# A change to a kernel

A Trainium2 kernel in raw Bass. Each change is traced through the code before it is run; then its result is given, and at the end why.

## The inputs

The reference program's inputs, by name, type and shape:

~~~text
dense_ctx: float32 [512, 16]
ids: int32 [512, 32]
tbl_0: float32 [1000, 64]
tbl_1: float32 [1250, 64]
tbl_2: float32 [1250, 64]
tbl_3: float32 [1250, 64]
tbl_4: float32 [1000, 64]
tbl_5: float32 [1250, 64]
tbl_6: float32 [125000, 64]
tbl_7: float32 [12500, 64]
tbl_8: float32 [1250, 64]
tbl_9: float32 [1000, 64]
tbl_10: float32 [12500, 64]
tbl_11: float32 [1250, 64]
tbl_12: float32 [1000, 64]
tbl_13: float32 [1000, 64]
tbl_14: float32 [1250, 64]
tbl_15: float32 [1250, 64]
tbl_16: float32 [1000, 64]
tbl_17: float32 [1250, 64]
tbl_18: float32 [1250, 64]
tbl_19: float32 [1250, 64]
tbl_20: float32 [1250, 64]
tbl_21: float32 [1000, 64]
tbl_22: float32 [1250, 64]
tbl_23: float32 [125000, 64]
tbl_24: float32 [12500, 64]
tbl_25: float32 [125000, 64]
tbl_26: float32 [1250, 64]
tbl_27: float32 [1000, 64]
tbl_28: float32 [1250, 64]
tbl_29: float32 [1250, 64]
tbl_30: float32 [1250, 64]
tbl_31: float32 [1250, 64]
W_top1: float32 [512, 512]
b_top1: float32 [512]
W_top2: float32 [512, 256]
b_top2: float32 [256]
W_top3: float32 [256, 1]
L0_rec_kernel: float32 [64, 496, 64]
~~~

## The kernel

This version passes the check below.

~~~python
from contextlib import ExitStack
import numpy as np
import concourse.bass as bass
from concourse import mybir
ALU = mybir.AluOpType
ACT = mybir.ActivationFunctionType
F32 = mybir.dt.float32
F32R = mybir.dt.float32r
I32 = mybir.dt.int32
B, F, E = 512, 32, 64
D1, D2, DENSE = 512, 256, 16
P = 128
BT = B // P
NC = F // 2
NPAIR = F * (F - 1) // 2
ZT = (NPAIR + DENSE) // P
CHUNK_UNITS = 4
CHUNK_BLOCKS = 2 * CHUNK_UNITS
CHUNK = CHUNK_BLOCKS * P
K_SLOTS = 3
SLOTS = 3
PROD_SLOTS = 6
SPLIT_SLOTS = 2
X_SLOTS = 6
SEL_AT = 31
def pair_index(i, j):
    return i * (2 * F - i - 1) // 2 + j - i - 1
def make_blocks():
    blocks = []
    for j in range(2, F):
        blocks += [(a, j) for a in range(j // 2)]
        if j % 4 == 3:
            blocks += [(j // 2 - 1, j - 2), (j // 2, j)]
    return [block for n in range(0, len(blocks), 2) for block in sorted(blocks[n:n + 2])]
def block_pairs(a, j):
    return [(i, j) for i in (2 * a, 2 * a + 1) if i < j]
def place_rows(blocks):
    room = [[32] * 4 for _ in range(ZT)]
    room[ZT - 1][3] -= DENSE
    tile, odd, places, rows = 0, None, [], np.full(NPAIR + DENSE, -1, np.int64)
    for a, j in blocks:
        pairs = block_pairs(a, j)
        if not any(room[tile]):
            tile += 1
        quad = int(np.argmax(room[tile])) if len(pairs) == 2 or odd is None else odd
        if len(pairs) == 1:
            odd = quad if odd is None else None
        full = 32 - (DENSE if (tile, quad) == (ZT - 1, 3) else 0)
        at = full - room[tile][quad]
        room[tile][quad] -= len(pairs)
        assert room[tile][quad] >= 0
        for k, (i, j) in enumerate(pairs):
            rows[tile * P + 32 * quad + at + k] = pair_index(i, j)
        places.append((tile, quad, at, at == 0, room[tile][quad] == 0))
    rows[rows < 0] = NPAIR + np.arange(DENSE)
    return places, rows
BLOCKS = make_blocks()
PLACES, Z_ROWS = place_rows(BLOCKS)
NU = len(BLOCKS) // 2
N_CHUNKS = NU // CHUNK_UNITS
Z_CLOSES = [max(n for n, p in enumerate(PLACES) if p[0] == t) for t in range(ZT)]
Z_SIGNALS = sorted(set(Z_CLOSES) | set(range(3, 2 * NU, 4)))
Z_ROWS_LAST = P - DENSE
ALONE_UNTIL = 12
GROUPS = [(f,) for f in range(1, ALONE_UNTIL)] + [(f, f + 1) for f in range(ALONE_UNTIL, F, 2)]
def group_of(f):
    return next(g for g, fields in enumerate(GROUPS) if f in fields)
def z_signal(block):
    return 1 + sum(n < block for n in Z_SIGNALS)
def make_steps():
    lat, first, row = 0.2, 5.0, 1.06
    unit_t, sum_t, turn_t, mult_t, klo_t, khi_t, pool_t = 0.88, 1.0, 0.43, 1.2, 1.15, 1.05, 2.4
    arrive = [first + row * BT * (f + 1) for f in range(F)]
    pool_free = arrive[-1]
    pe = act = dve = pool = 0.0
    steps, on_pool = [], []
    split_end, hl_turned, hl_out, xt_out, klo_end = [], [], [], [], []
    unit_end, mult_end, sums_end, slot_free = [], [], [], []
    hl_of = {f: g for g, fields in enumerate(GROUPS) for f in fields}
    def split(g):
        nonlocal act, dve
        free = hl_turned[g - SPLIT_SLOTS] if g >= SPLIT_SLOTS else 0.0
        act = max(act, arrive[GROUPS[g][-1]], free + lat) + 0.2 + 0.21 * len(GROUPS[g])
        dve = max(dve, act + lat) + 0.1 + 0.27 * len(GROUPS[g])
        split_end.append(dve)
        steps.append(("split", g))
    def ksplit(m):
        nonlocal act, dve, pool
        free = unit_end[CHUNK_UNITS * (m - K_SLOTS + 1) - 1] if m >= K_SLOTS else 0.0
        act = max(act, free + lat, 6.0 + 3 * m) + khi_t
        if act > pool_free:
            pool = max(pool, act + lat) + pool_t
            klo_end.append(pool)
            on_pool.append(m)
        else:
            dve = max(dve, act + lat) + klo_t
            klo_end.append(dve)
        steps.append(("ksplit", m))
    def slot():
        return slot_free[-SLOTS] + lat if len(slot_free) >= SLOTS else 0.0
    for m in range(K_SLOTS):
        ksplit(m)
    while len(sums_end) < NU // 2 - 1:
        options = []
        g, c, u, v = len(hl_out), len(xt_out), len(unit_end), len(sums_end)
        if g < len(split_end):
            options.append((max(pe, split_end[g] + lat, slot()), 0, "hl"))
        if c < NC:
            at = max(arrive[2 * c + 1], xt_out[-1] + lat if c else 0.0)
            options.append((max(pe, at), 1, "xt"))
        if u < NU:
            pair = BLOCKS[2 * u:2 * u + 2]
            groups = [hl_of[j] for _, j in pair]
            enough = u < PROD_SLOTS or len(sums_end) > (u - PROD_SLOTS) // 2
            if max(groups) < g and max(a for a, _ in pair) < c and enough:
                at = max(hl_out[k] for k in groups) + lat
                options.append((max(pe, at, slot(), klo_end[u // CHUNK_UNITS] + lat), 2, "unit"))
        if 2 * v + 2 <= u and v < NU // 2 - 1:
            options.append((max(pe, mult_end[2 * v + 1] + lat), 3, "sum"))
        soon = min(options)[0] if options else 1e9
        if len(split_end) < len(GROUPS):
            g = len(split_end)
            if arrive[GROUPS[g][-1]] <= soon and (g < SPLIT_SLOTS or g - SPLIT_SLOTS < len(hl_turned)):
                split(g)
                continue
        at, _, what = min(options)
        if what == "hl":
            g = len(hl_out)
            pe = at + turn_t * len(GROUPS[g])
            hl_turned.append(pe)
            act = max(act, pe + lat) + 0.15 + 0.43 * len(GROUPS[g])
            hl_out.append(act)
            slot_free.append(act)
            steps.append(("hl", g))
        if what == "xt":
            pe = at + turn_t
            act = max(act, pe + lat) + 0.58
            xt_out.append(act)
            steps.append(("xt", len(xt_out) - 1))
        if what == "unit":
            pe = at + unit_t
            unit_end.append(pe)
            dve = max(dve, pe + lat, xt_out[max(a for a, _ in pair)] + lat) + mult_t
            mult_end.append(dve)
            slot_free.append(dve)
            steps.append(("unit", u))
            m = (u + 1) // CHUNK_UNITS + K_SLOTS - 1
            if (u + 1) % CHUNK_UNITS == 0 and m < N_CHUNKS:
                ksplit(m)
        if what == "sum":
            pe = at + sum_t
            sums_end.append(pe)
            steps.append(("sum", v))
            for t in range(ZT - 1):
                if 4 * v <= Z_CLOSES[t] < 4 * v + 4:
                    act = max(act, pe + lat) + 0.6
                    pe = max(pe, act + lat)
    return steps, on_pool[0]
STEPS, POOL_FIRST = make_steps()
SLOT_USERS = [step for step in STEPS if step[0] in ("hl", "unit")]
SLOT_OF = {step: n % SLOTS for n, step in enumerate(SLOT_USERS)}
LAST_SLOT = SLOT_OF["unit", NU - 1]
TOWER_SLOTS = [(LAST_SLOT + 1) % SLOTS, (LAST_SLOT + 2) % SLOTS]
def selectors():
    s = np.zeros((P, 2, 64), np.float32)
    s[:E, :, SEL_AT] = 1
    s[E:, 0, SEL_AT + 1] = 1
    return s
def build(nc, ids, tables, kblocks, dense_t, w1, b1, w2, b2, w3, ident, sel, y):
    with ExitStack() as ctx:
        def sb(name, shape, dt=F32):
            return ctx.enter_context(nc.sbuf_tensor(name, shape, dt))
        def sem(name):
            return ctx.enter_context(nc.semaphore(name))
        ids_sb = sb("ids_sb", [P, F, BT], I32)
        ident_sb = sb("ident_sb", [P, P])
        sel_sb = sb("sel_sb", [P, 2, 64])
        x_nat = sb("x_nat", [P, X_SLOTS, BT, 2, E])
        x_parts = sb("x_parts", [P, SPLIT_SLOTS, BT, 2, 2, E], F32R)
        x_t = sb("x_t", [P, NC, B])
        x_hl = sb("x_hl", [P, F, B], F32R)
        k_raw = sb("k_raw", [P, K_SLOTS, CHUNK])
        k_hi = sb("k_hi", [P, K_SLOTS, CHUNK], F32R)
        k_lo = sb("k_lo", [P, K_SLOTS, CHUNK], F32R)
        prod = sb("prod", [P, PROD_SLOTS, 2, B])
        z_t = sb("z_t", [P, ZT, B])
        w1_sb = sb("w1_sb", [P, ZT, D1])
        w2_sb = sb("w2_sb", [P, D1 // P, D2])
        w3_sb = sb("w3_sb", [P, D2 // P])
        b1_sb = sb("b1_sb", [P, D1 // P])
        b2_sb = sb("b2_sb", [P, D2 // P])
        h1_t = k_raw[:, 0:2, :].rearrange("p s (n b) -> p (s n) b", b=B)
        h2_t = k_raw[:, 2, :].rearrange("p (n b) -> p n b", b=B)
        y_sb = sb("y_sb", [1, B])
        t_ps = ctx.enter_context(nc.psum_tensor("t_ps", [P, 2 * SLOTS, B], F32))
        z_ps = ctx.enter_context(nc.psum_tensor("z_ps", [P, B], F32))
        turn_ps = ctx.enter_context(nc.psum_tensor("turn_ps", [P, BT, P], F32))
        def h1_ps(n):
            return t_ps[:, 2 * TOWER_SLOTS[n // 2] + n % 2, :]
        def h2_ps(n):
            return t_ps[:, 2 * LAST_SLOT + n, :]
        ids_in = sem("ids_in")
        consts_in = sem("consts_in")
        tower_in = sem("tower_in")
        dense_in = sem("dense_in")
        gathered = [sem(f"gathered{f}") for f in range(F)]
        k_in = [sem(f"k_in{s}") for s in range(K_SLOTS)]
        x_hi_done = sem("x_hi_done")
        x_lo_done = sem("x_lo_done")
        hl_turned = sem("hl_turned")
        hl_out = sem("hl_out")
        xt_turned = sem("xt_turned")
        xt_out = sem("xt_out")
        k_hi_done = sem("k_hi_done")
        k_lo_dve = sem("k_lo_dve")
        k_lo_pool = sem("k_lo_pool")
        units_done = sem("units_done")
        prod_done = sem("prod_done")
        z_summed = sem("z_summed")
        z_out = sem("z_out")
        h1_ps_done = sem("h1_ps_done")
        h1_act = sem("h1_act")
        h1_dve = sem("h1_dve")
        h2_ps_done = sem("h2_ps_done")
        h2_act = sem("h2_act")
        h2_dve = sem("h2_dve")
        y_ps_done = sem("y_ps_done")
        y_done = sem("y_done")
        y_stored = sem("y_stored")
        block = ctx.enter_context(nc.Block())
        def wait_k_lo(eng, m):
            if m < POOL_FIRST:
                eng.wait_ge(k_lo_dve, m + 1)
            else:
                eng.wait_ge(k_lo_pool, m - POOL_FIRST + 1)
        def parts_of(g):
            first, n = GROUPS[g][0], len(GROUPS[g])
            parts = x_parts[:, g % SPLIT_SLOTS, :, 0:n, :, :]
            rows = x_nat[:, (first // 2) % X_SLOTS, :, first % 2:first % 2 + n, :]
            return parts, rows
        @block.sync
        def _(sp):
            sp.dma_start(ids_sb[:, :, :], ids).then_inc(ids_in, 16)
            sp.dma_start(ident_sb[:, :], ident).then_inc(consts_in, 16)
            sp.dma_start(sel_sb[:, :, :], sel).then_inc(consts_in, 16)
            for m in range(N_CHUNKS):
                s = m % K_SLOTS
                if m >= K_SLOTS:
                    wait_k_lo(sp, m - K_SLOTS)
                for half in range(2):
                    sp.dma_start(k_raw[half * E:(half + 1) * E, s, :],
                                 kblocks[:, m * CHUNK:(m + 1) * CHUNK]).then_inc(k_in[s], 16)
                if m == 2 * K_SLOTS:
                    sp.dma_start(w1_sb[:, :, :], w1).then_inc(tower_in, 16)
                    sp.dma_start(w2_sb[:, :, :], w2).then_inc(tower_in, 16)
                    sp.dma_start(w3_sb[:, :], w3).then_inc(tower_in, 16)
                    sp.dma_start(b1_sb[:, :], b1).then_inc(tower_in, 16)
                    sp.dma_start(b2_sb[:, :], b2).then_inc(tower_in, 16)
                    sp.dma_start(z_t[P - DENSE:P, ZT - 1, :], dense_t).then_inc(dense_in, 16)
            sp.wait_ge(y_done, 1)
            sp.dma_start(y, y_sb[:, :]).then_inc(y_stored, 16)
            sp.wait_ge(y_stored, 16)
        @block.gpsimd
        def _(pool):
            pool.wait_ge(ids_in, 16)
            for f in range(F):
                c = f // 2
                if f % 2 == 0 and c >= X_SLOTS:
                    old = 2 * (c - X_SLOTS) + 1
                    pool.wait_ge(x_lo_done, 1 + group_of(old))
                    pool.wait_ge(xt_turned, c - X_SLOTS + 1)
                for bt in range(BT):
                    pool.indirect_dma_start(
                        x_nat[:, c % X_SLOTS, bt, f % 2, :], None, tables[f],
                        bass.IndirectOffsetOnAxis(ap=ids_sb[:, f, bt:bt + 1], axis=0),
                    ).then_inc(gathered[f], 16)
            for m in range(POOL_FIRST, N_CHUNKS):
                s = m % K_SLOTS
                pool.wait_ge(k_hi_done, m + 1)
                pool.wait_ge(units_done, CHUNK_UNITS * (m - K_SLOTS + 1))
                nc.gpsimd.tensor_tensor(k_lo[:, s, :], k_raw[:, s, :], k_hi[:, s, :].bitcast(F32),
                                        ALU.subtract).then_inc(k_lo_pool, 1)
        @block.scalar
        def _(act):
            for what, n in STEPS:
                if what == "ksplit":
                    s = n % K_SLOTS
                    act.wait_ge(k_in[s], 32 * (n // K_SLOTS + 1))
                    if n >= K_SLOTS:
                        act.wait_ge(units_done, CHUNK_UNITS * (n - K_SLOTS + 1))
                    nc.scalar.activation(k_hi[:, s, :], k_raw[:, s, :], ACT.Copy).then_inc(k_hi_done, 1)
                if what == "split":
                    for f in GROUPS[n]:
                        act.wait_ge(gathered[f], 16 * BT)
                    if n >= SPLIT_SLOTS:
                        act.wait_ge(hl_turned, n - SPLIT_SLOTS + 1)
                    parts, rows = parts_of(n)
                    nc.scalar.activation(parts[:, :, :, 0, :], rows, ACT.Copy).then_inc(x_hi_done, 1)
                if what == "hl":
                    first, size, s = GROUPS[n][0], len(GROUPS[n]), SLOT_OF[what, n]
                    act.wait_ge(hl_turned, n + 1)
                    nc.scalar.activation(x_hl[:, first:first + size, :], t_ps[:, 2 * s:2 * s + size, :],
                                         ACT.Copy).then_inc(hl_out, 1)
                if what == "xt":
                    act.wait_ge(xt_turned, n + 1)
                    nc.scalar.activation(x_t[:, n, :], turn_ps[:, :, :].rearrange("p t b -> p (t b)"),
                                         ACT.Copy).then_inc(xt_out, 1)
                if what == "sum":
                    for t in range(ZT - 1):
                        if 4 * n <= Z_CLOSES[t] < 4 * n + 4:
                            act.wait_ge(z_summed, z_signal(Z_CLOSES[t]))
                            nc.scalar.activation(z_t[:, t, :], z_ps[:, :], ACT.Copy).then_inc(z_out, 1)
            act.wait_ge(z_summed, z_signal(Z_CLOSES[ZT - 1]))
            nc.scalar.activation(z_t[0:Z_ROWS_LAST, ZT - 1, :], z_ps[0:Z_ROWS_LAST, :],
                                 ACT.Copy).then_inc(z_out, 1)
            for n in range(0, D1 // P, 2):
                act.wait_ge(h1_ps_done, n + 1)
                act.wait_ge(tower_in, 16 * 5)
                nc.scalar.activation(h1_t[:, n, :], h1_ps(n), ACT.Relu,
                                     bias=b1_sb[:, n:n + 1]).then_inc(h1_act, 1)
            act.wait_ge(h2_ps_done, 1)
            nc.scalar.activation(h2_t[:, 0, :], h2_ps(0), ACT.Relu,
                                 bias=b2_sb[:, 0:1]).then_inc(h2_act, 1)
        @block.vector
        def _(dve):
            for what, n in STEPS:
                if what == "split":
                    dve.wait_ge(x_hi_done, n + 1)
                    parts, rows = parts_of(n)
                    nc.vector.tensor_tensor(parts[:, :, :, 1, :], rows, parts[:, :, :, 0, :].bitcast(F32),
                                            ALU.subtract).then_inc(x_lo_done, 1)
                if what == "ksplit" and n < POOL_FIRST:
                    s = n % K_SLOTS
                    dve.wait_ge(k_hi_done, n + 1)
                    if n >= K_SLOTS:
                        dve.wait_ge(units_done, CHUNK_UNITS * (n - K_SLOTS + 1))
                    nc.vector.tensor_tensor(k_lo[:, s, :], k_raw[:, s, :], k_hi[:, s, :].bitcast(F32),
                                            ALU.subtract).then_inc(k_lo_dve, 1)
                if what == "unit":
                    s, a, a2 = SLOT_OF[what, n], BLOCKS[2 * n][0], BLOCKS[2 * n + 1][0]
                    if a == a2:
                        by = x_t[:, a:a + 1, :].to_broadcast([P, 2, B])
                    else:
                        by = x_t[:, a:a2 + 1:a2 - a, :]
                    dve.wait_ge(units_done, n + 1)
                    dve.wait_ge(xt_out, max(a, a2) + 1)
                    if n >= PROD_SLOTS:
                        dve.wait_ge(z_summed, z_signal(2 * (n - PROD_SLOTS) + 1))
                    nc.vector.tensor_tensor(prod[:, n % PROD_SLOTS, :, :], t_ps[:, 2 * s:2 * s + 2, :],
                                            by, ALU.mult).then_inc(prod_done, 1)
            for k, n in enumerate(range(1, D1 // P, 2)):
                dve.wait_ge(h1_ps_done, n + 1)
                dve.wait_ge(tower_in, 16 * 5)
                nc.vector.tensor_scalar(h1_t[:, n, :], h1_ps(n), b1_sb[:, n:n + 1], 0.0,
                                        ALU.add, ALU.max).then_inc(h1_dve, 1)
            dve.wait_ge(h2_ps_done, 2)
            nc.vector.tensor_scalar(h2_t[:, 1, :], h2_ps(1), b2_sb[:, 1:2], 0.0,
                                    ALU.add, ALU.max).then_inc(h2_dve, 1)
            dve.wait_ge(y_ps_done, 1)
            nc.vector.tensor_copy(y_sb[:, :], z_ps[0:1, :]).then_inc(y_done, 1)
        @block.tensor
        def _(pe):
            def wait_slot(step):
                use = SLOT_USERS.index(step)
                if use >= SLOTS:
                    what, n = SLOT_USERS[use - SLOTS]
                    if what == "hl":
                        pe.wait_ge(hl_out, n + 1)
                    else:
                        pe.wait_ge(prod_done, n + 1)
                return SLOT_OF[step]
            def turn_hl(g):
                s = wait_slot(("hl", g))
                pe.wait_ge(x_lo_done, g + 1)
                parts, _ = parts_of(g)
                for k in range(len(GROUPS[g])):
                    for bt in range(BT):
                        last = nc.tensor.transpose(
                            t_ps[:, 2 * s + k, bt * P:(bt + 1) * P],
                            parts[:, bt, k, :, :].bitcast(F32).rearrange("p h e -> p (h e)"), ident_sb[:, :])
                last.then_inc(hl_turned, 1)
            def turn_xt(c):
                for f in (2 * c, 2 * c + 1):
                    pe.wait_ge(gathered[f], 16 * BT)
                if c:
                    pe.wait_ge(xt_out, c)
                for bt in range(BT):
                    last = nc.tensor.transpose(turn_ps[:, bt, :],
                                               x_nat[:, c % X_SLOTS, bt, :, :].rearrange("p a e -> p (a e)"),
                                               ident_sb[:, :])
                last.then_inc(xt_turned, 1)
            def products(u):
                s = wait_slot(("unit", u))
                m = u // CHUNK_UNITS
                if u % CHUNK_UNITS == 0:
                    wait_k_lo(pe, m)
                for q in range(2):
                    at = ((2 * u + q) % CHUNK_BLOCKS) * P
                    j = BLOCKS[2 * u + q][1]
                    pe.wait_ge(hl_out, group_of(j) + 1)
                    for k, part in enumerate((k_hi, k_lo)):
                        last = nc.tensor.matmul(t_ps[:, 2 * s + q, :], part[:, m % K_SLOTS, at:at + P],
                                                x_hl[:, j, :], start=(k == 0), stop=(k == 1))
                last.then_inc(units_done, 1)
            def sums(v):
                pe.wait_ge(prod_done, 2 * v + 2)
                for n in range(4 * v, 4 * v + 4):
                    tile, quad, at, first, final = PLACES[n]
                    lone = int(len(block_pairs(*BLOCKS[n])) == 1)
                    if tile and n == Z_CLOSES[tile - 1] + 1:
                        pe.wait_ge(z_out, tile)
                    last = nc.tensor.matmul(z_ps[32 * quad:32 * quad + 32, :],
                                            sel_sb[:, lone, SEL_AT - at:SEL_AT - at + 32],
                                            prod[:, (n // 2) % PROD_SLOTS, n % 2, :],
                                            start=first, stop=final)
                    if n in Z_SIGNALS:
                        last.then_inc(z_summed, 1)
            def tower1(t):
                pe.wait_ge(z_out, t + 1)
                for n in range(D1 // P):
                    last = nc.tensor.matmul(h1_ps(n), w1_sb[:, t, n * P:(n + 1) * P], z_t[:, t, :],
                                            start=(t == 0), stop=(t == ZT - 1))
                    if t == ZT - 1:
                        last.then_inc(h1_ps_done, 1)
            pe.wait_ge(consts_in, 32)
            for what, n in STEPS:
                if what == "hl":
                    turn_hl(n)
                if what == "xt":
                    turn_xt(n)
                if what == "unit":
                    products(n)
                if what == "sum":
                    sums(n)
            pe.wait_ge(tower_in, 16 * 5)
            pe.wait_ge(dense_in, 16)
            pe.wait_ge(prod_done, NU - 1)
            for t in range(ZT - 1):
                tower1(t)
            sums(NU // 2 - 1)
            tower1(ZT - 1)
            for t in range(D1 // P):
                if t % 2 == 0:
                    pe.wait_ge(h1_act, t // 2 + 1)
                else:
                    pe.wait_ge(h1_dve, t // 2 + 1)
                for n in range(D2 // P):
                    last = nc.tensor.matmul(h2_ps(n), w2_sb[:, t, n * P:(n + 1) * P],
                                            h1_t[:, t, :], start=(t == 0), stop=(t == D1 // P - 1))
                    if t == D1 // P - 1:
                        last.then_inc(h2_ps_done, 1)
            pe.wait_ge(h2_act, 1)
            nc.tensor.matmul(z_ps[0:1, :], w3_sb[:, 0:1], h2_t[:, 0, :], start=True, stop=False)
            pe.wait_ge(h2_dve, 1)
            nc.tensor.matmul(z_ps[0:1, :], w3_sb[:, 1:2], h2_t[:, 1, :], start=False,
                             stop=True).then_inc(y_ps_done, 1)
def lay_out(inputs):
    f32 = np.float32
    k = np.asarray(inputs["L0_rec_kernel"])
    blocks = np.zeros((E, 2 * NU, 2, E), f32)
    for n in range(2 * NU):
        for h, (i, j) in enumerate(block_pairs(*BLOCKS[n])):
            blocks[:, n, h, :] = k[:, pair_index(i, j), :]
    rows = lambda w, t: np.ascontiguousarray(w.reshape(t, P, -1).transpose(1, 0, 2))
    out = {
        "ids": np.ascontiguousarray(np.asarray(inputs["ids"]).reshape(BT, P, F).transpose(1, 2, 0)),
        "kblocks": blocks.reshape(E, 2 * NU * P),
        "dense_t": np.ascontiguousarray(np.asarray(inputs["dense_ctx"]).T),
        "w1": rows(np.asarray(inputs["W_top1"])[Z_ROWS], ZT),
        "b1": np.ascontiguousarray(np.asarray(inputs["b_top1"]).reshape(D1 // P, P).T),
        "w2": rows(np.asarray(inputs["W_top2"]), D1 // P),
        "b2": np.ascontiguousarray(np.asarray(inputs["b_top2"]).reshape(D2 // P, P).T),
        "w3": np.ascontiguousarray(np.asarray(inputs["W_top3"]).reshape(D2 // P, P).T),
        "ident": np.eye(P, dtype=f32),
        "sel": selectors(),
    }
    for f in range(F):
        out[f"tbl_{f}"] = np.ascontiguousarray(inputs[f"tbl_{f}"])
    return out
def kernel(**inputs):
    import concourse.bacc as bacc
    from concourse.bass_utils import run_bass_kernel_spmd
    arrays = lay_out(inputs)
    nc = bacc.Bacc("TRN2", target_bir_lowering=False, num_devices=1)
    ap = {name: nc.dram_tensor(name, a.shape, mybir.dt.from_np(a.dtype), kind="ExternalInput").ap()
          for name, a in arrays.items()}
    y = nc.dram_tensor("y", (1, B), F32, kind="ExternalOutput").ap()
    build(nc, ap["ids"], [ap[f"tbl_{f}"] for f in range(F)], ap["kblocks"], ap["dense_t"], ap["w1"],
          ap["b1"], ap["w2"], ap["b2"], ap["w3"], ap["ident"], ap["sel"], y)
    result = run_bass_kernel_spmd(nc, [arrays], core_ids=[0])
    return result.results[0]["y"].reshape(B, 1)
~~~

## The check

Each version is built for the chip and then run in the instruction-level simulator with its race detector on. The run must end, and the outputs must be finite and agree with the reference within bounds. A version can fail by a data race, a semaphore race, a deadlock, NaN or inf, wrong values, a read of memory that it has not written, or a refusal by the build. The simulator fills memory that was never written with NaN and refuses most reads of bytes that still belong to an earlier tile.

## Change 1, to the kernel above

~~~diff
--- before.py
+++ after.py
@@ -21,6 +21,7 @@
 SLOTS = 3
 PROD_SLOTS = 6
 SPLIT_SLOTS = 2
+MOVE_SLOTS = 2
 X_SLOTS = 6
 SEL_AT = 31
 def pair_index(i, j):
@@ -61,34 +62,36 @@
 Z_CLOSES = [max(n for n, p in enumerate(PLACES) if p[0] == t) for t in range(ZT)]
 Z_SIGNALS = sorted(set(Z_CLOSES) | set(range(3, 2 * NU, 4)))
 Z_ROWS_LAST = P - DENSE
-ALONE_UNTIL = 12
-GROUPS = [(f,) for f in range(1, ALONE_UNTIL)] + [(f, f + 1) for f in range(ALONE_UNTIL, F, 2)]
-def group_of(f):
-    return next(g for g, fields in enumerate(GROUPS) if f in fields)
+TURNED = range(1, 12)
+MOVED = range(TURNED.stop // 2, NC)
 def z_signal(block):
     return 1 + sum(n < block for n in Z_SIGNALS)
 def make_steps():
-    lat, first, row = 0.2, 5.0, 1.06
+    lat, row, arrival = 0.2, 1.06, 2.0
     unit_t, sum_t, turn_t, mult_t, klo_t, khi_t, pool_t = 0.88, 1.0, 0.43, 1.2, 1.15, 1.05, 2.4
-    arrive = [first + row * BT * (f + 1) for f in range(F)]
-    pool_free = arrive[-1]
-    pe = act = dve = pool = 0.0
+    pool_from = 75.0
+    pe = act = dve = 0.0
+    pool = 3.5
     steps, on_pool = [], []
-    split_end, hl_turned, hl_out, xt_out, klo_end = [], [], [], [], []
+    arrive, split_end, hl_turned, xt_out, xt_turned, klo_end = [], [], [], [], [], []
     unit_end, mult_end, sums_end, slot_free = [], [], [], []
-    hl_of = {f: g for g, fields in enumerate(GROUPS) for f in fields}
-    def split(g):
-        nonlocal act, dve
-        free = hl_turned[g - SPLIT_SLOTS] if g >= SPLIT_SLOTS else 0.0
-        act = max(act, arrive[GROUPS[g][-1]], free + lat) + 0.2 + 0.21 * len(GROUPS[g])
-        dve = max(dve, act + lat) + 0.1 + 0.27 * len(GROUPS[g])
-        split_end.append(dve)
-        steps.append(("split", g))
+    x_ready = {}
+    def gather():
+        nonlocal pool
+        f = len(arrive)
+        if f % 2 == 0 and f // 2 >= X_SLOTS:
+            pool = max(pool, xt_turned[f // 2 - X_SLOTS])
+        pool += row * BT
+        arrive.append(pool + arrival)
+        steps.append(("gather", f))
+    def can_gather():
+        c = len(arrive) // 2
+        return len(arrive) < F and (c < X_SLOTS or c - X_SLOTS < len(xt_turned))
     def ksplit(m):
         nonlocal act, dve, pool
         free = unit_end[CHUNK_UNITS * (m - K_SLOTS + 1) - 1] if m >= K_SLOTS else 0.0
         act = max(act, free + lat, 6.0 + 3 * m) + khi_t
-        if act > pool_free:
+        if act > pool_from:
             pool = max(pool, act + lat) + pool_t
             klo_end.append(pool)
             on_pool.append(m)
@@ -102,41 +105,52 @@
         ksplit(m)
     while len(sums_end) < NU // 2 - 1:
         options = []
-        g, c, u, v = len(hl_out), len(xt_out), len(unit_end), len(sums_end)
-        if g < len(split_end):
-            options.append((max(pe, split_end[g] + lat, slot()), 0, "hl"))
-        if c < NC:
+        f, c, u, v = len(hl_turned) + 1, len(xt_out), len(unit_end), len(sums_end)
+        if f <= len(split_end):
+            options.append((max(pe, split_end[f - 1] + lat, slot()), 0, "hl"))
+        if c < NC and 2 * c + 1 < len(arrive):
             at = max(arrive[2 * c + 1], xt_out[-1] + lat if c else 0.0)
             options.append((max(pe, at), 1, "xt"))
         if u < NU:
             pair = BLOCKS[2 * u:2 * u + 2]
-            groups = [hl_of[j] for _, j in pair]
             enough = u < PROD_SLOTS or len(sums_end) > (u - PROD_SLOTS) // 2
-            if max(groups) < g and max(a for a, _ in pair) < c and enough:
-                at = max(hl_out[k] for k in groups) + lat
+            if all(j in x_ready for _, j in pair) and max(a for a, _ in pair) < c and enough:
+                at = max(x_ready[j] for _, j in pair) + lat
                 options.append((max(pe, at, slot(), klo_end[u // CHUNK_UNITS] + lat), 2, "unit"))
         if 2 * v + 2 <= u and v < NU // 2 - 1:
             options.append((max(pe, mult_end[2 * v + 1] + lat), 3, "sum"))
         soon = min(options)[0] if options else 1e9
-        if len(split_end) < len(GROUPS):
-            g = len(split_end)
-            if arrive[GROUPS[g][-1]] <= soon and (g < SPLIT_SLOTS or g - SPLIT_SLOTS < len(hl_turned)):
-                split(g)
-                continue
+        if can_gather() and pool < soon + 1.0:
+            gather()
+            continue
+        f = len(split_end) + 1
+        if f in TURNED and f < len(arrive) and arrive[f] <= soon and f - 1 - SPLIT_SLOTS < len(hl_turned):
+            free = hl_turned[f - 1 - SPLIT_SLOTS] if f > SPLIT_SLOTS else 0.0
+            act = max(act, arrive[f], free + lat) + 0.41
+            dve = max(dve, act + lat) + 0.37
+            split_end.append(dve)
+            steps.append(("split", f))
+            continue
         at, _, what = min(options)
         if what == "hl":
-            g = len(hl_out)
-            pe = at + turn_t * len(GROUPS[g])
+            f = len(hl_turned) + 1
+            pe = at + turn_t
             hl_turned.append(pe)
-            act = max(act, pe + lat) + 0.15 + 0.43 * len(GROUPS[g])
-            hl_out.append(act)
+            act = max(act, pe + lat) + 0.58
+            x_ready[f] = act
             slot_free.append(act)
-            steps.append(("hl", g))
+            steps.append(("hl", f))
         if what == "xt":
             pe = at + turn_t
             act = max(act, pe + lat) + 0.58
+            xt_turned.append(pe)
             xt_out.append(act)
-            steps.append(("xt", len(xt_out) - 1))
+            steps.append(("xt", c))
+            if c in MOVED:
+                act += lat + 0.6
+                dve = max(dve, act + lat) + 0.65
+                x_ready[2 * c] = x_ready[2 * c + 1] = dve + 3.0
+                steps.append(("move", c))
         if what == "unit":
             pe = at + unit_t
             unit_end.append(pe)
@@ -151,16 +165,16 @@
             pe = at + sum_t
             sums_end.append(pe)
             steps.append(("sum", v))
-            for t in range(ZT - 1):
-                if 4 * v <= Z_CLOSES[t] < 4 * v + 4:
-                    act = max(act, pe + lat) + 0.6
-                    pe = max(pe, act + lat)
+            if any(4 * v <= z < 4 * v + 4 for z in Z_CLOSES[:ZT - 2]):
+                act = max(act, pe + lat) + 0.6
+                pe = max(pe, act + lat)
     return steps, on_pool[0]
 STEPS, POOL_FIRST = make_steps()
 SLOT_USERS = [step for step in STEPS if step[0] in ("hl", "unit")]
 SLOT_OF = {step: n % SLOTS for n, step in enumerate(SLOT_USERS)}
 LAST_SLOT = SLOT_OF["unit", NU - 1]
 TOWER_SLOTS = [(LAST_SLOT + 1) % SLOTS, (LAST_SLOT + 2) % SLOTS]
+TURN_BANK_TILE = ZT - 1
 def selectors():
     s = np.zeros((P, 2, 64), np.float32)
     s[:E, :, SEL_AT] = 1
@@ -176,9 +190,11 @@
         ident_sb = sb("ident_sb", [P, P])
         sel_sb = sb("sel_sb", [P, 2, 64])
         x_nat = sb("x_nat", [P, X_SLOTS, BT, 2, E])
-        x_parts = sb("x_parts", [P, SPLIT_SLOTS, BT, 2, 2, E], F32R)
+        x_parts = sb("x_parts", [P, SPLIT_SLOTS, BT, 2, E], F32R)
         x_t = sb("x_t", [P, NC, B])
         x_hl = sb("x_hl", [P, F, B], F32R)
+        move_hi = sb("move_hi", [P, MOVE_SLOTS, B], F32R)
+        move_lo = sb("move_lo", [P, MOVE_SLOTS, B], F32R)
         k_raw = sb("k_raw", [P, K_SLOTS, CHUNK])
         k_hi = sb("k_hi", [P, K_SLOTS, CHUNK], F32R)
         k_lo = sb("k_lo", [P, K_SLOTS, CHUNK], F32R)
@@ -211,6 +227,9 @@
         hl_out = sem("hl_out")
         xt_turned = sem("xt_turned")
         xt_out = sem("xt_out")
+        move_hi_done = sem("move_hi_done")
+        move_lo_done = sem("move_lo_done")
+        moved = [sem(f"moved{s}") for s in range(MOVE_SLOTS)]
         k_hi_done = sem("k_hi_done")
         k_lo_dve = sem("k_lo_dve")
         k_lo_pool = sem("k_lo_pool")
@@ -233,53 +252,71 @@
                 eng.wait_ge(k_lo_dve, m + 1)
             else:
                 eng.wait_ge(k_lo_pool, m - POOL_FIRST + 1)
-        def parts_of(g):
-            first, n = GROUPS[g][0], len(GROUPS[g])
-            parts = x_parts[:, g % SPLIT_SLOTS, :, 0:n, :, :]
-            rows = x_nat[:, (first // 2) % X_SLOTS, :, first % 2:first % 2 + n, :]
-            return parts, rows
+        def wait_moved(eng, c):
+            k = MOVED.index(c)
+            eng.wait_ge(moved[k % MOVE_SLOTS], 64 * (k // MOVE_SLOTS + 1))
+        def z_bank(t):
+            if t == TURN_BANK_TILE:
+                return turn_ps[:, :, :].rearrange("p t b -> p (t b)")
+            return z_ps[:, :]
         @block.sync
         def _(sp):
             sp.dma_start(ids_sb[:, :, :], ids).then_inc(ids_in, 16)
             sp.dma_start(ident_sb[:, :], ident).then_inc(consts_in, 16)
             sp.dma_start(sel_sb[:, :, :], sel).then_inc(consts_in, 16)
-            for m in range(N_CHUNKS):
+            def load_k(m):
                 s = m % K_SLOTS
                 if m >= K_SLOTS:
                     wait_k_lo(sp, m - K_SLOTS)
                 for half in range(2):
                     sp.dma_start(k_raw[half * E:(half + 1) * E, s, :],
                                  kblocks[:, m * CHUNK:(m + 1) * CHUNK]).then_inc(k_in[s], 16)
-                if m == 2 * K_SLOTS:
-                    sp.dma_start(w1_sb[:, :, :], w1).then_inc(tower_in, 16)
-                    sp.dma_start(w2_sb[:, :, :], w2).then_inc(tower_in, 16)
-                    sp.dma_start(w3_sb[:, :], w3).then_inc(tower_in, 16)
-                    sp.dma_start(b1_sb[:, :], b1).then_inc(tower_in, 16)
-                    sp.dma_start(b2_sb[:, :], b2).then_inc(tower_in, 16)
-                    sp.dma_start(z_t[P - DENSE:P, ZT - 1, :], dense_t).then_inc(dense_in, 16)
+            def load_tower():
+                sp.dma_start(w1_sb[:, :, :], w1).then_inc(tower_in, 16)
+                sp.dma_start(w2_sb[:, :, :], w2).then_inc(tower_in, 16)
+                sp.dma_start(w3_sb[:, :], w3).then_inc(tower_in, 16)
+                sp.dma_start(b1_sb[:, :], b1).then_inc(tower_in, 16)
+                sp.dma_start(b2_sb[:, :], b2).then_inc(tower_in, 16)
+                sp.dma_start(z_t[P - DENSE:P, ZT - 1, :], dense_t).then_inc(dense_in, 16)
+            for m in range(K_SLOTS):
+                load_k(m)
+            for what, n in STEPS:
+                if what == "ksplit" and n + K_SLOTS < N_CHUNKS:
+                    load_k(n + K_SLOTS)
+                if what == "ksplit" and n == 2 * K_SLOTS:
+                    load_tower()
+                if what == "move":
+                    s = MOVED.index(n) % MOVE_SLOTS
+                    sp.wait_ge(move_lo_done, MOVED.index(n) + 1)
+                    for parity in range(2):
+                        src = slice(parity * E, (parity + 1) * E)
+                        for dst, part in ((slice(0, E), move_hi), (slice(E, P), move_lo)):
+                            sp.dma_start(x_hl[dst, 2 * n + parity, :].bitcast(F32),
+                                         part[src, s, :].bitcast(F32)).then_inc(moved[s], 16)
             sp.wait_ge(y_done, 1)
             sp.dma_start(y, y_sb[:, :]).then_inc(y_stored, 16)
             sp.wait_ge(y_stored, 16)
         @block.gpsimd
         def _(pool):
             pool.wait_ge(ids_in, 16)
-            for f in range(F):
-                c = f // 2
-                if f % 2 == 0 and c >= X_SLOTS:
-                    old = 2 * (c - X_SLOTS) + 1
-                    pool.wait_ge(x_lo_done, 1 + group_of(old))
-                    pool.wait_ge(xt_turned, c - X_SLOTS + 1)
-                for bt in range(BT):
-                    pool.indirect_dma_start(
-                        x_nat[:, c % X_SLOTS, bt, f % 2, :], None, tables[f],
-                        bass.IndirectOffsetOnAxis(ap=ids_sb[:, f, bt:bt + 1], axis=0),
-                    ).then_inc(gathered[f], 16)
-            for m in range(POOL_FIRST, N_CHUNKS):
-                s = m % K_SLOTS
-                pool.wait_ge(k_hi_done, m + 1)
-                pool.wait_ge(units_done, CHUNK_UNITS * (m - K_SLOTS + 1))
-                nc.gpsimd.tensor_tensor(k_lo[:, s, :], k_raw[:, s, :], k_hi[:, s, :].bitcast(F32),
-                                        ALU.subtract).then_inc(k_lo_pool, 1)
+            for what, n in STEPS:
+                if what == "gather":
+                    f, c = n, n // 2
+                    if f % 2 == 0 and c >= X_SLOTS:
+                        pool.wait_ge(xt_turned, c - X_SLOTS + 1)
+                        if 2 * (c - X_SLOTS) + 1 in TURNED:
+                            pool.wait_ge(x_lo_done, 2 * (c - X_SLOTS) + 1)
+                    for bt in range(BT):
+                        pool.indirect_dma_start(
+                            x_nat[:, c % X_SLOTS, bt, f % 2, :], None, tables[f],
+                            bass.IndirectOffsetOnAxis(ap=ids_sb[:, f, bt:bt + 1], axis=0),
+                        ).then_inc(gathered[f], 16)
+                if what == "ksplit" and n >= POOL_FIRST:
+                    s = n % K_SLOTS
+                    pool.wait_ge(k_hi_done, n + 1)
+                    pool.wait_ge(units_done, CHUNK_UNITS * (n - K_SLOTS + 1))
+                    nc.gpsimd.tensor_tensor(k_lo[:, s, :], k_raw[:, s, :], k_hi[:, s, :].bitcast(F32),
+                                            ALU.subtract).then_inc(k_lo_pool, 1)
         @block.scalar
         def _(act):
             for what, n in STEPS:
@@ -290,28 +327,33 @@
                         act.wait_ge(units_done, CHUNK_UNITS * (n - K_SLOTS + 1))
                     nc.scalar.activation(k_hi[:, s, :], k_raw[:, s, :], ACT.Copy).then_inc(k_hi_done, 1)
                 if what == "split":
-                    for f in GROUPS[n]:
-                        act.wait_ge(gathered[f], 16 * BT)
-                    if n >= SPLIT_SLOTS:
-                        act.wait_ge(hl_turned, n - SPLIT_SLOTS + 1)
-                    parts, rows = parts_of(n)
-                    nc.scalar.activation(parts[:, :, :, 0, :], rows, ACT.Copy).then_inc(x_hi_done, 1)
+                    act.wait_ge(gathered[n], 16 * BT)
+                    if n > SPLIT_SLOTS:
+                        act.wait_ge(hl_turned, n - SPLIT_SLOTS)
+                    nc.scalar.activation(x_parts[:, n % SPLIT_SLOTS, :, 0, :],
+                                         x_nat[:, (n // 2) % X_SLOTS, :, n % 2, :],
+                                         ACT.Copy).then_inc(x_hi_done, 1)
                 if what == "hl":
-                    first, size, s = GROUPS[n][0], len(GROUPS[n]), SLOT_OF[what, n]
-                    act.wait_ge(hl_turned, n + 1)
-                    nc.scalar.activation(x_hl[:, first:first + size, :], t_ps[:, 2 * s:2 * s + size, :],
+                    act.wait_ge(hl_turned, n)
+                    nc.scalar.activation(x_hl[:, n, :], t_ps[:, 2 * SLOT_OF[what, n], :],
                                          ACT.Copy).then_inc(hl_out, 1)
                 if what == "xt":
                     act.wait_ge(xt_turned, n + 1)
                     nc.scalar.activation(x_t[:, n, :], turn_ps[:, :, :].rearrange("p t b -> p (t b)"),
                                          ACT.Copy).then_inc(xt_out, 1)
+                if what == "move":
+                    act.wait_ge(xt_out, n + 1)
+                    if n - MOVE_SLOTS in MOVED:
+                        wait_moved(act, n - MOVE_SLOTS)
+                    nc.scalar.activation(move_hi[:, MOVED.index(n) % MOVE_SLOTS, :], x_t[:, n, :],
+                                         ACT.Copy).then_inc(move_hi_done, 1)
                 if what == "sum":
                     for t in range(ZT - 1):
                         if 4 * n <= Z_CLOSES[t] < 4 * n + 4:
                             act.wait_ge(z_summed, z_signal(Z_CLOSES[t]))
-                            nc.scalar.activation(z_t[:, t, :], z_ps[:, :], ACT.Copy).then_inc(z_out, 1)
+                            nc.scalar.activation(z_t[:, t, :], z_bank(t), ACT.Copy).then_inc(z_out, 1)
             act.wait_ge(z_summed, z_signal(Z_CLOSES[ZT - 1]))
-            nc.scalar.activation(z_t[0:Z_ROWS_LAST, ZT - 1, :], z_ps[0:Z_ROWS_LAST, :],
+            nc.scalar.activation(z_t[0:Z_ROWS_LAST, ZT - 1, :], z_bank(ZT - 1)[0:Z_ROWS_LAST, :],
                                  ACT.Copy).then_inc(z_out, 1)
             for n in range(0, D1 // P, 2):
                 act.wait_ge(h1_ps_done, n + 1)
@@ -325,10 +367,16 @@
         def _(dve):
             for what, n in STEPS:
                 if what == "split":
-                    dve.wait_ge(x_hi_done, n + 1)
-                    parts, rows = parts_of(n)
-                    nc.vector.tensor_tensor(parts[:, :, :, 1, :], rows, parts[:, :, :, 0, :].bitcast(F32),
+                    dve.wait_ge(x_hi_done, n)
+                    parts = x_parts[:, n % SPLIT_SLOTS, :, :, :]
+                    nc.vector.tensor_tensor(parts[:, :, 1, :], x_nat[:, (n // 2) % X_SLOTS, :, n % 2, :],
+                                            parts[:, :, 0, :].bitcast(F32),
                                             ALU.subtract).then_inc(x_lo_done, 1)
+                if what == "move":
+                    s = MOVED.index(n) % MOVE_SLOTS
+                    dve.wait_ge(move_hi_done, MOVED.index(n) + 1)
+                    nc.vector.tensor_tensor(move_lo[:, s, :], x_t[:, n, :], move_hi[:, s, :].bitcast(F32),
+                                            ALU.subtract).then_inc(move_lo_done, 1)
                 if what == "ksplit" and n < POOL_FIRST:
                     s = n % K_SLOTS
                     dve.wait_ge(k_hi_done, n + 1)
@@ -365,19 +413,17 @@
                 if use >= SLOTS:
                     what, n = SLOT_USERS[use - SLOTS]
                     if what == "hl":
-                        pe.wait_ge(hl_out, n + 1)
+                        pe.wait_ge(hl_out, n)
                     else:
                         pe.wait_ge(prod_done, n + 1)
                 return SLOT_OF[step]
-            def turn_hl(g):
-                s = wait_slot(("hl", g))
-                pe.wait_ge(x_lo_done, g + 1)
-                parts, _ = parts_of(g)
-                for k in range(len(GROUPS[g])):
-                    for bt in range(BT):
-                        last = nc.tensor.transpose(
-                            t_ps[:, 2 * s + k, bt * P:(bt + 1) * P],
-                            parts[:, bt, k, :, :].bitcast(F32).rearrange("p h e -> p (h e)"), ident_sb[:, :])
+            def turn_hl(f):
+                s = wait_slot(("hl", f))
+                pe.wait_ge(x_lo_done, f)
+                for bt in range(BT):
+                    part = x_parts[:, f % SPLIT_SLOTS, bt, :, :].bitcast(F32)
+                    last = nc.tensor.transpose(t_ps[:, 2 * s, bt * P:(bt + 1) * P],
+                                               part.rearrange("p h e -> p (h e)"), ident_sb[:, :])
                 last.then_inc(hl_turned, 1)
             def turn_xt(c):
                 for f in (2 * c, 2 * c + 1):
@@ -397,7 +443,10 @@
                 for q in range(2):
                     at = ((2 * u + q) % CHUNK_BLOCKS) * P
                     j = BLOCKS[2 * u + q][1]
-                    pe.wait_ge(hl_out, group_of(j) + 1)
+                    if j in TURNED:
+                        pe.wait_ge(hl_out, j)
+                    else:
+                        wait_moved(pe, j // 2)
                     for k, part in enumerate((k_hi, k_lo)):
                         last = nc.tensor.matmul(t_ps[:, 2 * s + q, :], part[:, m % K_SLOTS, at:at + P],
                                                 x_hl[:, j, :], start=(k == 0), stop=(k == 1))
@@ -407,9 +456,11 @@
                 for n in range(4 * v, 4 * v + 4):
                     tile, quad, at, first, final = PLACES[n]
                     lone = int(len(block_pairs(*BLOCKS[n])) == 1)
-                    if tile and n == Z_CLOSES[tile - 1] + 1:
+                    if tile == TURN_BANK_TILE and n == Z_CLOSES[tile - 1] + 1:
+                        pe.wait_ge(xt_out, NC)
+                    elif tile and n == Z_CLOSES[tile - 1] + 1:
                         pe.wait_ge(z_out, tile)
-                    last = nc.tensor.matmul(z_ps[32 * quad:32 * quad + 32, :],
+                    last = nc.tensor.matmul(z_bank(tile)[32 * quad:32 * quad + 32, :],
                                             sel_sb[:, lone, SEL_AT - at:SEL_AT - at + 32],
                                             prod[:, (n // 2) % PROD_SLOTS, n % 2, :],
                                             start=first, stop=final)
~~~

### Trace

1. Hunks in order.
- Constants: `MOVE_SLOTS = 2`, `TURNED = range(1, 12)`, `MOVED = range(6, 16)`; the groups go.
- `make_steps`: new "gather" and "move" steps, hl/split count by field, `pool_from = 75.0`, and z stalls are modelled for tiles 0 and 1 only.
- `TURN_BANK_TILE = 3` puts tile 3 in `turn_ps`.
- SBUF: `x_parts` halves; `move_hi` and `move_lo` are new. Semaphores: `move_hi_done`, `move_lo_done`, `moved[0..1]`.
- sync: K loads, tower loads and moves follow STEPS. gpsimd: gathers and `k_lo` work interleave.
- scalar, vector and tensor: per-field split/hl, the move pair, new waits before products, `z_bank`, and `pe.wait_ge(xt_out, NC)` at tile 3.

2. Space, in bytes per partition. ids, ident and sel take 1536, `x_nat` 12288, `x_parts` 4096, `x_t` 32768, `x_hl` 65536, the move buffers 8192, the three k buffers 36864, `prod` 24576, `z_t` 8192, w1 8192, w2 4096, w3/b1/b2 32 and `y_sb` 2048. The sum is 208416. The Trainium skill's SBUF page gives about 208 KiB usable, so about 4,400 are left. PSUM remains 6+1+1 = 8 banks.

3. Do the moved rows hold the right data? `x_t[:, c, :]` has field 2c on partitions 0..63 and 2c+1 on 64..127, because `x_nat` is turned as "(a e)". A move sends `part[src, s, :]` with src = parity half, hi to 0..63 and lo to 64..127 of `x_hl[.., 2n+parity, :]`. The old turn used "(h e)": hi below, lo above. The layouts agree. Both DMA sides are bitcast to F32, so there is no cast, which a sync-queue DMA could not do. Whether the builder asks for more of an F32R matmul operand written by a DMA, the Trainium skill does not say; the values were rounded before the copy.

4. Move slots. c=6 is k=0, s=0, wait value 64; c=8 is k=2, s=0, wait 128; c=15 is k=9, s=1, wait 320. Four DMAs of 16 give 64 per move. Can move 8's increments meet move 6's wait? Its DMAs wait `move_lo_done >= 3`; DVE waits `move_hi_done >= 3`; ACT before that does `wait_moved(act, 6)`, so moved[0] is already 64. That chain also protects both `move_hi` and `move_lo` from overwriting while DMAs read them. No mixed count exists, and each wait is for the full total.

5. Field counts. Split n starts at 1, so `x_hi_done`, `x_lo_done`, `hl_turned` and `hl_out` equal n after field n. Split 3 reuses x_parts slot 1 and waits `hl_turned >= 1`, field 1. Split 11 waits 9. Products wait `hl_out >= j` for j up to 11. Fields 12..31 are moved, and block (0,1) uses field 1. Field 0 never acts as j. Every `x_hl[:, j]` has a writer.

6. `x_nat` reuse. Gather 12 (c=6) waits `xt_turned >= 1` and `x_lo_done >= 1`. Gather 22 (c=11) waits 6 and 11. Gather 24 waits xt_turned 7 only; fields 12 and 13 are read by turn_xt alone. Field 2(c-6) was split before 2(c-6)+1, so it is covered. `can_gather` omits the split condition: could a gather step precede the split it waits for and lock? The gather comes about eleven fields later than the split's arrival, while splits are taken as soon as slots free and hl has priority 0. By then the split is long placed.

7. K flow on sync. `load_k(n+3)` sits at step ksplit n and waits k_lo of n. That k_lo runs in the same step on DVE or gpsimd, which need only k_hi and earlier units. First trip: ksplit 0 leads to load 3; last: ksplit 28 to load 31. A later move on sync is held only by earlier steps. k_hi and k_lo overwrites still wait `CHUNK_UNITS * (n - 2)`. Tower loads occur once, at n=6.

8. t_ps slots. An hl now writes bank 2s only. The next unit in that slot writes 2s and 2s+1 after `hl_out`; bank 2s+1's older reader was already awaited by `prod_done` before the hl. PE order carries that.

9. Tile 3 in `turn_ps`. There are 256 blocks, NU = 128. Blocks with j<=27: 182+14 = 196, with 378 pairs. Three j=28 blocks complete 384, so Z_CLOSES[2]=198 and block 199, inside sums(49), does `pe.wait_ge(xt_out, NC)`. Is turn_xt(15) before sum 49 in STEPS? If not, PE waits on its own later work and hangs. No assertion enforces it, so the schedule must be estimated.

10. Pool model: arrive[f] = 9.74 + 4.24f + 2.4k, with k chunks on pool since 75. PE costs about 0.88 + 0.5 = 1.38 per unit. Units for j<=11: 18, j<=13: 24, j<=15: 32, then 40, 50, 60, 72, 84, 98. Pair 12,13 is ready near 71, so 24 units end near 79 and POOL_FIRST is about 7 or 8. Continuing: 32 units near 90, 40 near 101, 50 near 117, 60 near 131, 72 near 149, 84 near 166, 98 near 185.

11. Gather 31 then starts with pool near 178, about 92 units done, chunk 25 issued, k = 18 or 19. So arrive[31] is 141.2 + 43.2 = 184.4, or 186.8. Sum 49 needs unit 99's multiply: about 187.8 + 0.2 + 1.2 + 0.2, near 189. At equal start times xt has priority 1 and sum 3. xt 15 therefore comes first by two to five units of time. The turns and the stalls at tiles 0 and 1, left out here, delay PE fully but the pool only partly, which widens the margin. This is thin, but favourable.

12. Given that order, the last ACT read of `turn_ps` has raised xt_out to 16 before block 199. Its quadrants start with `start=first`, clearing old bits there. ACT evacuating tile 2 reads `z_ps`, another bank. tower1(2) still waits `z_out >= 3`, and the final y matmul into `z_ps` follows that wait. The last evacuation reads `z_bank(3)[0:112, :]` after the z_summed signal; `dense_t` fills rows 112..127.

13. New operands: move copies are SBUF to SBUF on ACT; the DVE subtract has both inputs starting at partition 0, so no quadrant mismatch arises. x_t is written once per c, and DVE reads it after move_hi_done, which follows xt_out. The DMA into x_hl is awaited in full by PE through `wait_moved(pe, j // 2)`.

14. Weighing: no race or wrong index was found. The riskiest new access is tile 3's write into `turn_ps`, closed by `pe.wait_ge(xt_out, NC)` provided xt 15 precedes sum 49, which the estimate supports with small margin. A hang there is the main alternative, and a builder rule on DMA-written F32R data the second. The forecast is a pass.

Verdict before the run: it passes the check (chance of passing: 75 in 100).

### Result

The version deadlocked.

~~~text
DeadlockException: Deadlock detected!
simulate(): machine quiescent with 11 timeline(s) still parked — deadlock:
  Core 0: ACT waits for PE, PE waits for ACT.
  Core 0: ACT is stuck at I-883 (Activation, kernel.py:342): xt_turned (Sem143) is 15 and must be >= 16. PE I-2670 (Matmult, kernel.py:434) would add 1, but comes 5 instructions after I-2663, where PE is stuck.
  Core 0: PE is stuck at I-2663 (Matmult, kernel.py:463): xt_out (Sem144) is 15 and must be >= 16. ACT I-883 (Activation, kernel.py:342) would add 1, but ACT is stuck at it.
  Core 0: DVE is stuck at I-1380 (TensorTensor, kernel.py:378): move_hi_done (Sem145) is 9 and must be >= 10. ACT I-886 (Activation, kernel.py:348) would add 1, but comes 2 instructions after I-883, where ACT is stuck.
  Core 0: PL is stuck at I-674 (EventSemaphore, just before kernel.py:318): k_hi_done (Sem149) is 29 and must be >= 30. ACT I-889 (Activation, kernel.py:328) would add 1, but comes 4 instructions after I-883, where ACT is stuck; 2 more instructions would add to it.
  Core 0: SP is stuck at I-200 (DMACopy, kernel.py:294): move_lo_done (Sem146) is 9 and must be >= 10. DVE I-1380 (TensorTensor, kernel.py:378) would add 1, but DVE is stuck at it.
~~~

## Trying a fix

Step 9 named this hang: PE at I-2663 needs `xt_out` 16, but field pair 15's turn, I-2670, comes 5 instructions later. Step 11's estimated margin failed. `make_steps` must withhold any sum reaching tile 3 until all `NC` turns are issued; ordering there keeps the necessary wait intact.

~~~diff
--- before.py
+++ after.py
@@ -118,5 +118,6 @@
                 at = max(x_ready[j] for _, j in pair) + lat
                 options.append((max(pe, at, slot(), klo_end[u // CHUNK_UNITS] + lat), 2, "unit"))
-        if 2 * v + 2 <= u and v < NU // 2 - 1:
+        turns_issued = c == NC or 4 * v + 3 <= Z_CLOSES[ZT - 2]
+        if 2 * v + 2 <= u and v < NU // 2 - 1 and turns_issued:
             options.append((max(pe, mult_end[2 * v + 1] + lat), 3, "sum"))
         soon = min(options)[0] if options else 1e9
~~~

Sum 49 ends at block 199, past `Z_CLOSES[2]` = 198, so it now follows xt 15 in `STEPS`, whatever the model's times. If no option remains, the gather branch still runs, and its pair then offers xt, so the loop cannot run dry. No semaphore count or buffer changes. Slot order may shift, but `SLOT_OF` is derived from it. A fault in the unrun tail remains possible, though unlikely. Chance of passing: 90 in 100.

The patched version passed the check.

The patched version passed the check, which confirms that sum 49 had to follow xt 15; it was not run on a chip. The patch cures the fault, because the generator now enforces the order and the wait before tile 3 stays. It gives up the chance for blocks 196 to 198 to run before that turn. Splitting sum 49 at `Z_CLOSES[2]` is another place to mend, which was not run.

## Why change 1 failed

An in-order stream cannot pass a wait whose increment depends on its own later work; this follows from the code's program order. Before the change, tile 3 waited for `z_out`, which ACT raised after matmuls already issued, so modelled times could not close a cycle at that wait.

A chip would hang too: the waits are unsatisfiable in program order, which the Trainium skill's page on debugging hangs lists as a usual cause.

The trace in hindsight. Step 11 failed at "xt 15 therefore comes first by two to five units of time". Step 9 had asked the right question and found that no assertion enforces the order, but steps 10 and 11 answered it with a flat 1.38 per unit and 2.4 per Pool chunk. The idle jump in `max(pool, act + lat)` was left out, and likely delayed the last gathers. "Which widens the margin" was asserted, not computed.

The message shows the order. `k_hi_done` at 29 means that chunk 28 was placed, so units up to 103 precede xt 15, against about 98 by the times in steps 10 and 11. Unit 103 requires only sum 48, and the 5 instructions from I-2663 to I-2670 include the turn's four transposes and have no room for a unit's four matmuls, so the schedule ran as far as the `enough` test allowed before sum 49. Replaying `make_steps` exactly from its start through sum 49 would have shown this.

The recount of 198, block 199 and 141.2 holds. Step 14 named this hang as the main alternative but ranked it below a pass. Step 3's doubt about DMA-written F32R rows is settled for the check: the patched version keeps those moves.

To carry over. When a schedule generated from modelled times gains a wait whose increment depends on another step of the waiting engine, check that the generator always places that step first; if it only compares times, replay it exactly up to the wait, because an estimate with a thin margin does not rule out a deadlock.
